# Pre-norm gated delta-rule attention layer followed by a mixture of experts

A Trainium2 kernel in raw Bass, and a series of changes to it. Each change is traced through the code, then its result is given.

Every compute engine walks the same Python list `STEPS`, the tensor engine, ScalarE and VectorE running `prepare` for group `a` beside `finish` for the group before it, with loops over the middle groups. A group has 24 channel tiles (eight heads each of k, q and v). A tile passes from the tensor engine's `project` into one of two `pj` PSUM banks, through ScalarE's `evacuate` and `products`, GpSimd's `add` and VectorE's `first` and `last`, using `raw`, `tapA` and `tapB` slots in a ring of four. The other steps build the decay matrices, invert the triangular blocks, update the state `S` and apply the gate and output projection; a second phase computes the expert layer. Only explicit semaphore increments and waits order the engines, and most waits are for a running count computed from the group, chunk, half or tile index.

## The inputs

The reference program's inputs, by name, type and shape:

~~~text
L0_attn_hidden_states: float32 [2, 2048, 128]
L0_attn_qkv_w: float32 [3072, 128]
L0_attn_z_w: float32 [1024, 128]
L0_attn_b_w: float32 [8, 128]
L0_attn_a_w: float32 [8, 128]
L0_attn_conv_w: float32 [3072, 1, 4]
L0_attn_dt_bias: float32 [8]
L0_attn_A_log: float32 [8]
L0_attn_norm_w: float32 [128]
L0_attn_out_w: float32 [128, 1024]
L0_ffn_W_router: float32 [128, 8]
L0_ffn_b_router: float32 [8]
L0_ffn_W1: float32 [8, 128, 512]
L0_ffn_b1: float32 [8, 512]
L0_ffn_W2: float32 [8, 512, 128]
L0_ffn_b2: float32 [8, 128]
~~~

## The kernel

This version passes the check below. Parts that the changes do not touch are left out, as marked.

~~~python
import concourse.bass as bass
from concourse import mybir
from contextlib import ExitStack
import numpy as np
def preln_delta_moe_kernel(nc, x_in, qkv_t, z_t, ab_t, conv_w, dt_bias, a_log, norm_w, out_t,
                           router_w, router_b, w1, b1, w2, b2, eye, parity_eye, low_tri, keep_in, out):
    F32, F16, I32 = mybir.dt.float32, mybir.dt.float16, mybir.dt.int32
    ALU, ACT, AX = mybir.AluOpType, mybir.ActivationFunctionType, mybir.AxisListType
    ds = bass.ds
    B, T, D = x_in.shape
    H = ab_t.shape[1] // 2
    C = 128
    NCH = B * T // C
    GC = 2
    GT = GC * C
    NG = NCH // GC
    NT = qkv_t.shape[1] // 128
    TAPS = conv_w.shape[2]
    PAD = TAPS - 1
    W = GT + PAD
    U = 2
    HU = H // U
    BLK = 32
    NB = C // BLK
    NE = router_w.shape[1]
    FF = w1.shape[2]
    NF = FF // 128
    TW = 4
    WSCALE = 64.0
    RING = 4
    ctx = ExitStack()
    with ctx:
        ctx.enter_context(nc.allow_non_contiguous_dma("layout of blocks"))
        def sb(name, shape, dt=F32):
            return ctx.enter_context(nc.sbuf_tensor(name, shape, dt))
        def sem(name):
            return ctx.enter_context(nc.semaphore(name))
# ... lines 38 to 66 left out
        def part(i, k):
            n = GC * H * C
            return area[i][:, n * k:n * k + n].rearrange("p (g h c) -> p g h c", g=GC, h=H)
# ... lines 70 to 84 left out
        S = sb("S", [128, 2, H, 128])
        rhs = sb("rhs", [128, H, C])
        Us = sb("Us", [128, H, C])
        G = sb("G", [128, H, C])
        GTs = sb("GTs", [128, H, C])
        Y32.append(GTs[:, 4:6, :].rearrange("p a b -> p (a b)").rearrange("p (h c) -> p h c", h=H))
        Y64.append(GTs[:, 0:4, :].rearrange("p a b -> p (a b)").rearrange("p (h c) -> p h c", h=H))
        ssq = sb("ssq", [128, H])
        nac = sb("nac", [128, GC, H])
# ... lines 94 to 105 left out
        qflat = qT[0].rearrange("p a b -> p (a b)")
        x_sb = kq[:, 1].rearrange("p k h t -> p (k h t)").rearrange("p (c d) -> p c d", d=D)
        vflat = vT[:, :, :].rearrange("p a b -> p (a b)")
        ab = vflat[:, 1024:1024 + NCH * 2 * H].rearrange("p (c k) -> p c k", c=NCH)
# ... lines 110 to 119 left out
        pj = [ctx.enter_context(nc.psum_tensor(f"pj{i}", [128, 512], F32)) for i in range(2)]
        kx = [ctx.enter_context(nc.psum_tensor(f"kx{i}", [128, 512], F32)) for i in range(2)]
        rc = [ctx.enter_context(nc.psum_tensor(f"rc{i}", [128, 512], F32)) for i in range(2)]
        ob = [ctx.enter_context(nc.psum_tensor(f"ob{i}", [128, 512], F32)) for i in range(2)]
        merge_banks = [ob, kx]
        def heads(bank):
            return bank[:, :].rearrange("p (h c) -> p h c", h=HU)
        scr_alpha = nc.dram_tensor("scr_alpha", (B, 128, C), F32, kind="Internal").ap()
        scr_acum = nc.dram_tensor("scr_acum", (B, 128, C), F32, kind="Internal").ap()
        scr_x2 = nc.dram_tensor("scr_x2", (128, NCH, D), F32, kind="Internal").ap()
        scr_n = nc.dram_tensor("scr_n", (GC * NB * H, BLK, BLK), F32, kind="Internal").ap()
        scr_t = nc.dram_tensor("scr_t", (GC * NB * H, BLK, BLK), F32, kind="Internal").ap()
        alpha_rows = scr_alpha.rearrange("b (c h) t -> (b c) (h t)", h=H)
        acum_rows = scr_acum.rearrange("b (c h) t -> (b c) (h t)", h=H)
        def sems(names):
            return [sem(n) for n in names.split()]
# ... lines 136 to 146 left out
        (n_out, blk_in, inv_step, inv_done, t_out, t_in, rdiag, y32_mm, y32_sb, r32_mm, r32_sb, y64_mm, y64_sb,
         r64_mm, R_ready) = sems(
            "n_out blk_in inv_step inv_done t_out t_in rdiag y32_mm y32_sb r32_mm r32_sb y64_mm y64_sb r64_mm R_ready")
        (ks_mm, rhs_ready, u_mm, u_ready, sd_mm, S_ready, o_mm, sq_done, rms_step, g_ready, gtr_mm, gt_ready, out_mm,
         x2_ready) = sems(
            "ks_mm rhs_ready u_mm u_ready sd_mm S_ready o_mm sq_done rms_step g_ready gtr_mm gt_ready out_mm x2_ready")
        x2_out, xres_in = sem("x2_out"), sems("xres_in0 xres_in1")
        (f_w1raw, f_w2, f_small, f_whi, f_wlo, f_chain, f_xt, f_xhi, f_xlo, f_lg, f_sub, f_exp, f_wt, f_wtsb, f_b2,
         f_acc, f_h_mm, f_relu, f_y_mm, f_y, f_out) = sems(
            "f_w1raw f_w2 f_small f_whi f_wlo f_chain f_xt f_xhi f_xlo f_lg f_sub f_exp f_wt f_wtsb f_b2 "
            "f_acc f_h_mm f_relu f_y_mm f_y f_out")
        block = ctx.enter_context(nc.Block())
        def rsqrt_step(s, v, y, t):
            if s == 0:
                return nc.vector.tensor_single_scalar(t.bitcast(I32), v.bitcast(I32), 1, ALU.arith_shift_right)
            if s == 1:
                return nc.vector.tensor_scalar(y.bitcast(I32), t.bitcast(I32), -1.0, float(0x5F3759DF), ALU.mult, ALU.add)
            if s % 3 == 2:
                return nc.vector.tensor_tensor(t, y, y, ALU.mult)
            if s % 3 == 0:
                return nc.vector.scalar_tensor_tensor(out=t, in0=t, scalar=-0.5, in1=v, op0=ALU.mult, op1=ALU.mult)
            return nc.vector.scalar_tensor_tensor(out=y, in0=t, scalar=1.5, in1=y, op0=ALU.add, op1=ALU.mult)
        RSQ = 2 + 3 * 3
        HALVES = GC * U
        order = [H + h for h in range(H)] + list(range(H)) + [2 * H + h for h in range(H)]
        INV = 2 * BLK
        RMS = 1 + RSQ
        def woven(*lists):
            return [x[i] for i in range(max(map(len, lists))) for x in lists if i < len(x)]
        def tiles(n0, n1, fill=()):
            out, fill, slots = [], list(fill), 2 * (n1 - n0)
            per = -(-len(fill) // slots) if fill else 0
            for n in range(n0, n1):
                for k, step in enumerate((("first", n + 1), ("last", n))):
                    if k == 0:
                        out.append(("conv", n))
                    out += [step] + fill[:per]
                    fill = fill[per:]
            return out
        def inv(s0, s1):
            return [("inv", s) for s in range(s0, s1)]
        def rms(c):
            return [("rms", c, s) for s in range(RMS)]
        STEPS = ([("begin",)] + tiles(0, 2) + [("ks", 0)] + tiles(2, 3) + [("rdiag",), ("merge", 0)] + tiles(3, 4)
                 + [("scan", 0)] + tiles(4, 5) + [("merge", 1)] + tiles(5, 7) + [("merge", 2)] + tiles(7, 8)
                 + [("scan", 1), ("merge", 3)] + tiles(8, 9) + [("kk", 0), ("u", 0), ("kk", 1)] + tiles(9, 10)
                 + [("sd", 0)] + tiles(10, 11) + [("scale", 0), ("ks", 1), ("o", 0)] + tiles(11, 12)
                 + [("ktr", 0), ("u", 1)] + tiles(12, 14) + [("sd", 1)] + tiles(14, 15, inv(0, 2) + rms(0))
                 + [("g", 0), ("scale", 1)] + tiles(15, 17, inv(2, 14)) + [("out", 0), ("o", 1), ("ktr", 1)]
                 + tiles(17, 18, inv(14, 22)) + woven(rms(1), inv(22, 22 + RMS)) + [("g", 1)]
                 + tiles(18, 20, inv(22 + RMS, 52)) + [("out", 1)] + tiles(20, 22, inv(52, INV))
                 + [("z", 0), ("kq", 0)] + tiles(22, 23) + [("z", 1)] + tiles(23, 24) + [("kq", 1), ("vtr", 0), ("vtr", 1)])
        KX_USES = [(s, c) for s, *arg in STEPS if s in ("kk", "g", "ktr", "kq", "vtr") for c in arg]
        KX_TAKEN = {"kk": n_ready, "ktr": kd_ready, "kq": at_ready, "vtr": v_ready, "g": gt_ready}
        RMS_STEPS = 1 + RSQ
        f32n = lambda v: float(np.float32(v))
        ATANH = [f32n(1.0 / (2 * k + 1)) for k in range(9)]
        def column(g, c):
            return g * GT + (g // (NG // B)) * PAD + PAD + C * c
        def xflat(t):
            return t[:, :, :].rearrange("p b t -> p (b t)")
        def xtile(t, i):
            return xflat(t)[:, ds(i * (TW * C) + (i // (T // (TW * C))) * PAD + PAD, TW * C)]
        def bc(ap, shape):
            return ap.to_broadcast(shape)
        CHAIN_PREP = (2 + RMS_STEPS) * (NCH // TW) + 19
        F_PER = 2 + RMS_STEPS + 9
        w2_sb = area[0][:, :].rearrange("p (e f d) -> p e f d", e=NE, f=NF)
        w1raw = area[1][:, :].rearrange("p (e n) -> p e n", e=NE)
        w1h = area[2][:, :].bitcast(F16)
# ... lines 217 to 227 left out
        def _(sp):
            for dst, src in ((ident, eye), (par_eye32, parity_eye), (tri, low_tri), (keep, keep_in),
# ... lines 230 to 232 left out
                             (alog, bc(a_log.rearrange("(o h) -> o h", o=1), [128, H]))):
                sp.dma_start(dst[tuple(slice(None) for _ in dst.shape)], src).then_inc(s_const, 16)
            xt = x_in.rearrange("b (c p) d -> p (b c) d", p=128)
            for i in range(4):
# ... lines 237 to 247 left out
            def scales(a):
                for c in range(GC):
                    sp.wait_ge(s_scr, 32)
                    sp.wait_ge(decay_done, a * GC + c + 1)
                    sp.dma_start(alpha_b[:, c, :, :].rearrange("p h t -> p (h t)"),
                                 bc(alpha_rows[ds(a * GC + c, 1), :], [128, H * C])).then_inc(alpha_in[c], 16)
                    sp.wait_ge(s_scr, 32)
                    sp.wait_ge(aq_ready, a * GC + c + 1)
                    sp.wait_ge(scale_ready, a * GC + c + 1)
                    sp.dma_start(acum_b[:, c, :, :].rearrange("p h t -> p (h t)"),
                                 bc(acum_rows[ds(a * GC + c, 1), :], [128, H * C])).then_inc(acum_in[c], 16)
            def blocks_out(a):
                for c in range(GC):
                    sp.wait_ge(n_ready, a * HALVES + U * c + 2)
                    for b in range(NB):
                        q = (c * NB + b) * H
                        sp.dma_start(scr_n[q:q + H].rearrange("h i j -> i h j"),
                                     Nm[BLK * b:BLK * b + BLK, c, :, BLK * b:BLK * b + BLK]).then_inc(n_out, 16)
                sp.wait_ge(inv_done, a + 1)
                sp.wait_ge(n_out, a * (16 * GC * NB) + 16 * GC * NB)
                for par in range(2):
                    sp.dma_start(blkN[64 * par:64 * par + 64, :, :], scr_n).then_inc(blk_in, 16)
            def inverses_in(a):
# ... lines 271 to 277 left out
                for c in range(GC):
                    for b in range(NB):
                        q = (c * NB + b) * H
                        r = slice(BLK * b, BLK * b + BLK)
                        dst = T64[r, c, :, r] if b < 2 else T32[r, c, :, :]
                        sp.dma_start(dst, scr_t[q:q + H].rearrange("h i j -> i h j")).then_inc(t_in, 16)
            def x_load(g):
                for c in range(GC):
                    sp.wait_ge(s_scr, 32)
                    sp.wait_ge(x2_out, g * (16 * GC) + 16)
                    sp.dma_start(xres[:, c, :], xt[:, ds(g * GC + c, 1), :].rearrange("p a d -> p (a d)")
                                 ).then_inc(xres_in[c], 16)
            def x2_store(g, c):
                sp.wait_ge(s_scr, 32)
                sp.wait_ge(x2_ready, g * GC + c + 2)
                sp.dma_start(scr_x2[:, ds(g * GC + c, 1), :].rearrange("p a d -> p (a d)"), xres[:, c, :]).then_inc(x2_out, 16)
            def joined(g):
                scales(g + 1)
                x_load(g)
                blocks_out(g + 1)
                x2_store(g, 0)
                inverses_in(g + 1)
                x2_store(g, 1)
# ... lines 301 to 326 left out
        def _(pool):
# ... lines 328 to 332 left out
            pool.sem_inc(aq_ready, GC)
            pool.wait_ge(s_const, 128)
            pool.wait_ge(s_g, 1)
            def stages(a, par):
                def diag(c):
                    pool.wait_ge(decay_done, a * GC + c + GC)
                    nc.gpsimd.tensor_tensor(
                        beta_d[:, :, :], bc(ident[:, :].rearrange("p (o c) -> p o c", o=1), [128, H, C]),
                        bc(beta[:, ds(a * GC + c, 1), :].rearrange("p o (h u) -> p (o h) u", u=1), [128, H, C]),
                        ALU.mult).then_inc(diag_ready, 1)
                def add(n):
                    pool.wait_ge(prod_ready, a * NT + n + 1)
                    nc.gpsimd.tensor_tensor(tapA[:, n % RING, :], tapA[:, n % RING, :], tapB[:, n % RING, :],
                                            ALU.add).then_inc(sum_ready, 1)
                for step, *arg in STEPS:
                    if step == "begin":
                        diag(0)
                        add(0)
                    elif step == "conv" and arg[0] + 1 < NT:
                        add(arg[0] + 1)
                    elif step == "scan" and arg[0] == 0:
                        diag(1)
                    elif step == "kq":
                        c, = arg
                        pool.wait_ge(acum_in[c], a * 16 + 16)
                        pool.wait_ge(kq_ready, a * HALVES + U * c + 2)
                        qc = qT[par][:, :, C * c:C * c + C]
                        nc.gpsimd.tensor_tensor(qc, qc, acum_b[:, c, :, :], ALU.mult).then_inc(aq_ready, 1)
            stages(0, 0)
            with pool.Fori(0, (NG - 1) // 2) as i:
                stages(2 * i + 1, 1)
                stages(2 * i + 2, 0)
            stages(NG - 1, 1)
        @block.scalar
        def _(act):
            act.wait_ge(s_wraw, 80)
            for dst, src in ((wq_hi[:, 0:2048], kflat), (wq_hi[:, 2048:3072], qflat[:, 0:1024]),
                             (wz_hi[:, :], qflat[:, 1024:2048]), (wab_hi[:, :], vflat[:, 0:16])):
# ... lines 371 to 391 left out
            act.sem_inc(sq_done, U)
            def prepare(step, arg, a):
                def evacuate(n):
                    act.wait_ge(proj_ready, a * NT + n + 1)
                    act.wait_ge(conv_done, a * NT + n + 1)
                    nc.scalar.activation(raw[:, n % RING, 0:W], pj[n % 2][:, 0:W], ACT.Copy,
                                         scale=1.0 / WSCALE).then_inc(raw_ready, 1)
                def products(n):
                    t = order[n]
                    act.wait_ge(raw_ready, a * NT + n + 1)
                    nc.scalar.activation(tapB[:, n % RING, :], raw[:, n % RING, 2:2 + GT], ACT.Copy,
                                         scale=taps[:, t, 2:3])
                    nc.scalar.activation(tapA[:, n % RING, :], raw[:, n % RING, 3:3 + GT], ACT.Copy,
                                         scale=taps[:, t, 3:4]).then_inc(prod_ready, 1)
                if step == "begin":
                    evacuate(0)
                    evacuate(1)
                    products(0)
                elif step == "conv":
                    n, = arg
                    if n + 2 < NT:
                        evacuate(n + 2)
                    if n + 1 < NT:
                        products(n + 1)
                elif step == "vtr":
                    c, = arg
                    for u in range(U):
                        act.wait_ge(vtr_ready, a * HALVES + U * c + u + 1)
                        nc.scalar.activation(V[:, c, HU * u:HU * u + HU, :], heads(kx[u]), ACT.Copy).then_inc(v_ready, 1)
                elif step == "z":
                    c, = arg
                    for u in range(U):
                        act.wait_ge(z_mm, a * HALVES + U * c + u + 1)
                        nc.scalar.activation(zg[:, c, HU * u:HU * u + HU, :], heads(pj[u]), ACT.Tanh,
                                             scale=0.5 / WSCALE).then_inc(z_tanh, 1)
            def finish(step, arg, g):
                if step == "merge":
                    hop, = arg
                    for c in range(GC):
                        k = g * GC + c
                        y_bank, r_bank = merge_banks[c]
                        if hop == 0:
# ... lines 434 to 443 left out
                        elif hop == 2:
                            act.wait_ge(y64_mm, k + 1)
                            nc.scalar.activation(Y64[c][64:128], y_bank[64:128, :].rearrange("p (h c) -> p h c", h=H),
                                                 ACT.Copy).then_inc(y64_sb, 1)
                        else:
                            act.wait_ge(r64_mm, k + 1)
                            nc.scalar.activation(R[0:64, c, :, 64:128], r_bank[0:64, :].rearrange("p (h c) -> p h c", h=H),
# ... lines 451 to 456 left out
                elif step == "o":
                    c, = arg
                    for u in range(U):
                        act.wait_ge(o_mm, g * HALVES + U * c + u + 1)
                        act.wait_ge(sq_done, g * HALVES + U * c + u + U)
                        for h in range(HU):
                            last = nc.scalar.activation(G[:, HU * u + h, :], heads(ob[u])[:, h, :], ACT.Square,
                                                        accum_out=ssq[:, HU * u + h:HU * u + h + 1])
                        last.then_inc(sq_done, 1)
                elif step == "g":
                    c, = arg
# ... lines 468 to 470 left out
            def stages(g, a):
                for step, *arg in STEPS:
                    if g is not None:
                        finish(step, arg, g)
                    if a is not None:
                        prepare(step, arg, a)
            stages(None, 0)
            with act.Fori(0, (NG - 1) // 2) as i:
                stages(2 * i, 2 * i + 1)
                stages(2 * i + 1, 2 * i + 2)
            stages(NG - 2, NG - 1)
            stages(NG - 1, None)
            for e in range(NE):
                act.wait_ge(f_w1raw, 16 * NE)
# ... lines 485 to 503 left out
        def _(dve):
            count = [0]
            def link(ins, base=0):
                count[0] += 1
                ins.then_inc(s_chain, 1)
                dve.wait_ge(s_chain, base + count[0])
# ... lines 510 to 521 left out
            PER = 2 + RMS_STEPS
# ... lines 523 to 561 left out
            for k in range(7, 0, -1):
                link(nc.vector.scalar_tensor_tensor(out=tmp[3], in0=tmp[3], scalar=ATANH[k], in1=tmp[2],
                                                    op0=ALU.add, op1=ALU.mult))
            link(nc.vector.scalar_tensor_tensor(out=tmp[3], in0=tmp[3], scalar=1.0, in1=tmp[1], op0=ALU.add, op1=ALU.mult))
            link(nc.vector.tensor_scalar(tmp[3], tmp[3], 2.0, None, ALU.mult))
            link(nc.vector.scalar_tensor_tensor(out=tmp[0], in0=tmp[0], scalar=0.0, in1=tmp[3], op0=ALU.max, op1=ALU.add))
            dve.wait_ge(s_nexp, 1)
            nc.vector.tensor_tensor(v3(tmp[0]), v3(tmp[0]),
# ... lines 570 to 575 left out
            nc.vector.memset(rows0[:, :, 0:1], 0.0)
            nc.vector.tensor_tensor_scan(crow[:, 0, :], rows[:, 0, :], zrow, 1.0, ALU.mult, ALU.add)
            nc.vector.tensor_tensor_scan(crow[:, 1, :], rows[:, 1, :], zrow, 1.0, ALU.mult, ALU.add).then_inc(s_crow, 1)
            dve.wait_ge(s_scr, 32)
            dve.wait_ge(s_ncum, 1)
# ... lines 581 to 586 left out
            dve.sem_inc(x2_ready, 1)
            dve.sem_inc(S_ready, U)
            dve.sem_inc(g_ready, U)
            def half(t, c, u):
                return t[:, c, HU * u:HU * u + HU, :]
            def prepare(step, arg, g, a, par):
                if step == "begin":
                    step, arg = "first", [0]
                if step == "first" and arg[0] < NT:
                    n, = arg
                    dve.wait_ge(sum_ready, a * NT + n + 1)
                    nc.vector.scalar_tensor_tensor(out=tapB[:, n % RING, :], in0=raw[:, n % RING, 1:1 + GT],
                                                   scalar=taps[:, order[n], 1:2], in1=tapA[:, n % RING, :],
                                                   op0=ALU.mult, op1=ALU.add).then_inc(conv_mid, 1)
                elif step == "last":
                    n, = arg
                    dst = (kT[par], qT[par], vT)[n // H]
                    dve.wait_ge(conv_mid, a * NT + n + 1)
                    nc.vector.scalar_tensor_tensor(out=dst[:, n % H, :], in0=raw[:, n % RING, 0:GT],
                                                   scalar=taps[:, order[n], 0:1], in1=tapB[:, n % RING, :],
                                                   op0=ALU.mult, op1=ALU.add).then_inc(conv_done, 1)
                elif step == "scan":
                    c, = arg
                    dve.wait_ge(alpha_in[c], a * 16 + 16)
                    dve.wait_ge(diag_ready, a * GC + c + 1)
                    nc.vector.tensor_tensor_scan(decay[:, c, :, :].rearrange("p h c -> p (h c)"),
                                                 alpha_b[:, c, :, :].rearrange("p h c -> p (h c)"),
                                                 beta_d[:, :, :].rearrange("p h c -> p (h c)"),
                                                 0.0, ALU.mult, ALU.add).then_inc(decay_done, 1)
                elif step == "kk":
                    c, = arg
                    for u in range(U):
                        dve.wait_ge(kk_ready, a * HALVES + U * c + u + 1)
                        dve.wait_ge(decay_done, a * GC + c + 1 + GC)
                        nc.vector.tensor_tensor(half(Nm, c, u), heads(kx[u]), half(decay, c, u),
                                                ALU.mult).then_inc(n_ready, 1)
                elif step == "inv":
                    s, = arg
                    if s:
                        dve.wait_ge(inv_step, a * (INV - 1) + s)
                    if s == 0:
                        ins = nc.vector.tensor_copy(blkT[:, :, :], par_eye[:, :, :])
                    elif s == 1:
                        dve.wait_ge(blk_in, a * 32 + 32)
                        ins = nc.vector.memset(blkN[:, :, :].rearrange("p a b -> p (a b)")[:, 0:BLK * BLK:BLK + 1], -1.0)
                    else:
                        j = BLK - 1 - s // 2
                        r0, wd = (j + 1) // 2, BLK - j
                        nr = BLK // 2 - r0
                        if s % 2 == 0:
                            ins = nc.vector.tensor_tensor(prod[:, 0:nr, 0:wd], blkT[:, r0:, j:],
                                                          bc(blkN[:, j:j + 1, j:], [128, nr, wd]), ALU.mult)
                        else:
                            ins = nc.vector.tensor_reduce(blkT[:, r0:, j:j + 1], prod[:, 0:nr, 0:wd], AX.X, ALU.add,
                                                          negate=True)
                    ins.then_inc(inv_step if s < INV - 1 else inv_done, 1)
                elif step == "scale":
                    c, = arg
                    if g is not None:
                        dve.wait_ge(S_ready, g * HALVES + U * c + 2 + U)
                    dve.wait_ge(acum_in[c], a * 16 + 16)
                    end = keep[:, ds(a, 1)] if c == GC - 1 else 1.0
                    nc.vector.tensor_scalar(kd_scale[:, c, :], decay[:, c, :, C - 1], end, None, ALU.mult)
                    nc.vector.tensor_scalar(a_end[:, c, :], acum_b[:, c, :, C - 1], end, None, ALU.mult)
                    nc.vector.tensor_copy(nac[:, c, :], neg_acum[:, ds(a * GC + c, 1), :].rearrange("p a h -> p (a h)")
                                          ).then_inc(scale_ready, 1)
                elif step == "ktr":
                    c, = arg
                    for u in range(U):
                        dve.wait_ge(ktr_ready, a * HALVES + U * c + u + 1)
                        dve.wait_ge(scale_ready, a * GC + c + 1 + GC)
                        sc = kd_scale[:, c, HU * u:HU * u + HU].rearrange("p (h o) -> p h o", o=1)
                        nc.vector.tensor_tensor(half(kd, c, u), heads(kx[u]), bc(sc, [128, HU, C]),
                                                ALU.mult).then_inc(kd_ready, 1)
                elif step == "kq":
                    c, = arg
                    for u in range(U):
                        dve.wait_ge(kq_ready, a * HALVES + U * c + u + 1)
                        nc.vector.tensor_tensor(half(AT, c, u), heads(kx[u]), half(decay, c, u),
                                                ALU.mult).then_inc(at_ready, 1)
                elif step == "z":
                    c, = arg
                    for u in range(U):
                        dve.wait_ge(z_tanh, a * HALVES + U * c + u + 1)
                        nc.vector.scalar_tensor_tensor(out=half(zg, c, u), in0=half(zg, c, u), scalar=1.0,
                                                       in1=heads(pj[u]), op0=ALU.add, op1=ALU.mult).then_inc(zg_ready, 1)
            def finish(step, arg, g):
                if step == "rdiag":
                    dve.wait_ge(t_in, g * (16 * GC * NB) + 16 * GC * NB)
                    for c in range(GC):
                        for b in range(NB):
                            r = slice(BLK * b, BLK * b + BLK)
                            ins = nc.vector.transpose(R[r, c, :, r], T64[r, c, :, r] if b < 2 else T32[r, c, :, :])
                        ins.then_inc(rdiag, 1)
                elif step == "ks":
                    c, = arg
                    for u in range(U):
                        dve.wait_ge(ks_mm, g * HALVES + U * c + u + 1)
                        dve.wait_ge(v_ready, g * HALVES + U * c + u + 1)
                        for h in range(HU):
                            hh = HU * u + h
                            ins = nc.vector.scalar_tensor_tensor(out=rhs[:, hh, :], in0=heads(rc[u])[:, h, :],
                                                                 scalar=nac[:, c, hh:hh + 1], in1=V[:, c, hh, :],
                                                                 op0=ALU.mult, op1=ALU.add)
                        ins.then_inc(rhs_ready, 1)
                elif step == "sd":
                    c, = arg
                    for u in range(U):
                        dve.wait_ge(sd_mm, g * HALVES + U * c + u + 1)
                        for h in range(HU):
                            hh = HU * u + h
                            ins = nc.vector.scalar_tensor_tensor(out=S[:, 1 - c, hh, :], in0=S[:, c, hh, :],
                                                                 scalar=a_end[:, c, hh:hh + 1],
                                                                 in1=heads(rc[u])[:, h, :],
                                                                 op0=ALU.mult, op1=ALU.add)
                        ins.then_inc(S_ready, 1)
                elif step == "rms":
                    c, s = arg
                    if s == 0:
                        dve.wait_ge(sq_done, g * HALVES + U * c + 2 + U)
                        ins = nc.vector.tensor_scalar(rs[:, 0, 0:H], ssq[:, :], 1.0 / C, 1e-6, ALU.mult, ALU.add)
                    else:
                        dve.wait_ge(rms_step, (g * GC + c) * RMS + s)
                        ins = rsqrt_step(s - 1, rs[:, 0, 0:H], rs[:, 1, 0:H], rs[:, 2, 0:H])
                    ins.then_inc(rms_step, 1)
                elif step == "g":
                    c, = arg
                    dve.wait_ge(rms_step, (g * GC + c) * RMS + RMS)
                    for u in range(U):
                        for h in range(HU):
# ... lines 717 to 721 left out
                elif step == "out":
                    c, = arg
                    dve.wait_ge(xres_in[c], g * 16 + 16)
                    dve.wait_ge(out_mm, g * GC + c + 1)
                    nc.vector.tensor_tensor(xres[:, c, :], ob[0][:, 0:D], xres[:, c, :], ALU.add).then_inc(x2_ready, 1)
            def stages(g, a, par):
                for step, *arg in STEPS:
                    if g is not None:
                        finish(step, arg, g)
                    if a is not None:
                        prepare(step, arg, g, a, par)
# ... lines 733 to 746 left out
            with dve.Fori(0, NCH // TW) as i:
# ... lines 748 to 777 left out
                nc.vector.tensor_tensor(acc[:, :, :], kx[0][:, :].rearrange("p (a b) -> p a b", b=D), xs,
                                        ALU.add).then_inc(f_acc, 1)
                for e in range(NE):
                    dve.wait_ge(f_y_mm, i * NE + e + 3)
                    if e == 0:
                        dve.wait_ge(f_acc, i * 3 + 3)
                    else:
                        dve.wait_ge(f_y, i * NE + e + 1)
                    dst = xs if e == NE - 1 else acc[:, :, :]
                    py = rc[e % 2][:, :].rearrange("p (a b) -> p a b", b=D)
                    for j in range(TW):
                        ins = nc.vector.scalar_tensor_tensor(
                            out=x_sb[:, ds(i * TW + j, 1), :].rearrange("p a d -> p (a d)") if e == NE - 1 else acc[:, j, :],
                            in0=py[:, j, :], scalar=wts[:, j, e:e + 1],
                            in1=acc[:, j, :], op0=ALU.mult, op1=ALU.add)
                    ins.then_inc(f_y, 1)
        @block.tensor
        def _(pe):
            mm, tr = nc.tensor.matmul, nc.tensor.transpose
            def carry(o):
                mm(o, wab_hi[:, :], wab_hi[:, :], start=True, stop=True)
# ... lines 799 to 824 left out
            def wait_kx(step, c, u, g, a):
                k = KX_USES.index((step, c)) - 1
                while True:
                    kind, c0 = KX_USES[k]
                    if k < 0:
                        if g is not None:
                            pe.wait_ge(R_ready, g * GC + GC)
                        return
                    if (g if kind == "g" else a) is not None:
                        pe.wait_ge(KX_TAKEN[kind], (g if kind == "g" else a) * HALVES
                                   + U * c0 + u + 1 + (HALVES if kind == "g" else 0))
                        return
                    k -= 1
            def prepare(step, arg, g, a, par):
                def project(n):
                    t = order[n]
                    if n >= 2:
                        pe.wait_ge(raw_ready, a * NT + n - 1)
                    else:
                        pe.wait_ge(zg_ready, a * HALVES + U * (GC - 1) + n + 1)
                    w = slice(128 * t, 128 * t + 128)
                    cols = ds(column(a, 0) - PAD, W)
                    o = pj[n % 2][:, 0:W]
                    mm(o, wq_hi[:, w], xflat(xn_hi)[:, cols], start=True, stop=False)
                    mm(o, wq_lo[:, w], xflat(xn_hi)[:, cols], start=False, stop=False)
                    mm(o, wq_hi[:, w], xflat(xn_lo)[:, cols], start=False, stop=True).then_inc(proj_ready, 1)
                def by_head(c, u, lhs, rhs_, done, need):
                    pe.wait_ge(conv_done, a * NT + need + RING)
                    wait_kx(step, c, u, g, a)
                    for h in range(HU):
                        hh = HU * u + h
                        o = heads(kx[u])[:, h, :]
                        cs = slice(C * c, C * c + C)
                        if rhs_ is None:
                            ins = tr(o, lhs[:, hh, cs], ident[:, :])
                        else:
                            ins = mm(o, lhs[:, hh, cs], rhs_[:, hh, cs], start=True, stop=True)
                    ins.then_inc(done, 1)
                if step == "begin":
                    for n in range(3):
                        project(n)
                elif step == "conv" and arg[0] + 3 < NT:
                    project(arg[0] + 3)
                elif step == "kk":
                    for u in range(U):
                        by_head(arg[0], u, kT[par], kT[par], kk_ready, H)
                elif step == "ktr":
                    for u in range(U):
                        by_head(arg[0], u, kT[par], None, ktr_ready, H)
                elif step == "kq":
                    for u in range(U):
                        by_head(arg[0], u, kT[par], qT[par], kq_ready, 2 * H)
                elif step == "vtr":
                    for u in range(U):
                        by_head(arg[0], u, vT, None, vtr_ready, 3 * H)
                elif step == "z":
                    c, = arg
                    for u in range(U):
                        if c == 0:
                            pe.wait_ge(raw_ready, a * NT + NT - 1 + u)
                        else:
                            pe.wait_ge(zg_ready, a * HALVES + U * (c - 1) + u + 1 + HALVES)
                        cols = ds(column(a, c), C)
# ... lines 888 to 892 left out
            def merge(g, c, hop):
                k = g * GC + c
                y_bank, r_bank = merge_banks[c]
                if hop == 0:
                    pe.wait_ge(t_in, g * (16 * GC * NB) + 16 * GC * NB)
                    pe.wait_ge(rdiag, k + 1)
                    if c == 0:
                        pe.wait_ge(x2_ready, k + 1)
                    else:
                        pe.wait_ge(v_ready, g * HALVES + HALVES)
                    carry(y_bank[0:2 * H, 0:2 * H])
# ... lines 904 to 919 left out
                elif hop == 2:
# ... lines 921 to 925 left out
                    ins.then_inc(y64_mm, 1)
                else:
                    pe.wait_ge(y64_sb, k + 1)
                    carry(r_bank[96:96 + 2 * H, 0:2 * H])
# ... lines 930 to 933 left out
            def finish(step, arg, g, a, par):
# ... lines 935 to 937 left out
                elif step == "ks":
                    c, = arg
                    for u in range(U):
                        pe.wait_ge(S_ready, g * HALVES + U * c + u + 1)
                        for h in range(HU):
                            hh = HU * u + h
# ... lines 944 to 993 left out
            def stages(g, a, par):
                for step, *arg in STEPS:
                    if g is not None:
                        finish(step, arg, g, a, par)
                    if a is not None:
                        prepare(step, arg, g, a, par)
# ... lines 1000 to 1018 left out
                def up(e):
                    for f in range(NF):
                        n = e * NF + f
                        if n >= 2:
                            pe.wait_ge(f_relu, i * (NE * NF) + n - 1)
                        w = slice(128 * f, 128 * f + 128)
                        mm(pj[f % 2][:, :], w1_hi[:, e, w], x2_hi[:, :], start=True, stop=False)
                        mm(pj[f % 2][:, :], w1_lo[:, e, w], x2_hi[:, :], start=False, stop=False)
                        mm(pj[f % 2][:, :], w1_hi[:, e, w], x2_lo[:, :], start=False, stop=True).then_inc(f_h_mm, 1)
                def down(e):
                    pe.wait_ge(f_relu, i * (NE * NF) + e * NF + NF)
                    if e >= 2:
                        pe.wait_ge(f_y, i * NE + e)
                    for j in range(TW):
                        for f in range(NF):
                            ins = mm(rc[e % 2][:, D * j:D * j + D], hbuf[:, e % 2, f, C * j:C * j + C],
                                     w2_sb[:, e, f, :], start=(f == 0), stop=(f == NF - 1))
                    ins.then_inc(f_y_mm, 1)
# ... lines 1037 to 1049 left out
def kernel(**inputs):
# ... lines 1051 to 1054 left out
    NGROUPS, PER = 16, 8
# ... lines 1056 to 1086 left out
    for name, v in laid:
        v = np.ascontiguousarray(v)
        arrays[f"in_{name}"] = v
        args.append(nc.dram_tensor(f"in_{name}", v.shape, mybir.dt.from_np(v.dtype), kind="ExternalInput").ap())
    shape = a["attn_hidden_states"].shape
    args.append(nc.dram_tensor("out_0", shape, mybir.dt.float32, kind="ExternalOutput").ap())
# ... lines 1093 to 1096 left out
~~~

## The check

Each version is built for the chip and then run in the instruction-level simulator with its race detector on. The run must end, and the outputs must be finite and agree with the reference within bounds. A version can fail by a data race (a PSUM bank conflict among them), a semaphore race, a deadlock, NaN or inf, wrong values, a read of memory that it has not written, or a refusal by the build. The simulator fills memory that was never written with NaN and refuses most reads of bytes that still belong to an earlier tile.

## Change 1, to the kernel above

~~~diff
--- before.py
+++ after.py
@@ -168,20 +168,17 @@
             return nc.vector.scalar_tensor_tensor(out=y, in0=t, scalar=1.5, in1=y, op0=ALU.add, op1=ALU.mult)
         RSQ = 2 + 3 * 3
         HALVES = GC * U
-        order = [H + h for h in range(H)] + list(range(H)) + [2 * H + h for h in range(H)]
+        order = [H + h for h in range(H)] + [2 * H + h for h in range(H)] + list(range(H))
         INV = 2 * BLK
         RMS = 1 + RSQ
         def woven(*lists):
             return [x[i] for i in range(max(map(len, lists))) for x in lists if i < len(x)]
         def tiles(n0, n1, fill=()):
-            out, fill, slots = [], list(fill), 2 * (n1 - n0)
-            per = -(-len(fill) // slots) if fill else 0
+            out, fill = [], list(fill)
+            per = -(-len(fill) // (2 * (n1 - n0)))
             for n in range(n0, n1):
-                for k, step in enumerate((("first", n + 1), ("last", n))):
-                    if k == 0:
-                        out.append(("conv", n))
-                    out += [step] + fill[:per]
-                    fill = fill[per:]
+                out += [("conv", n), ("first", n + 1)] + fill[:per] + [("last", n)] + fill[per:2 * per]
+                fill = fill[2 * per:]
             return out
         def inv(s0, s1):
             return [("inv", s) for s in range(s0, s1)]
~~~

The change puts the v tiles before the q tiles in `order` and rewrites `tiles` to emit each tile's steps and fill without the inner loop. Two things are to be checked: whether `tiles` still emits the same step sequence, also with an empty `fill`, and whether the buffer that `last` picks with `(kT[par], qT[par], vT)[n // H]` matches the channels that `order[n]` names.

With an empty `fill`, `per` is 0 divided by `2 * (n1 - n0)`, so both slices are empty and a tile gives `("conv", n)`, `("first", n + 1)`, `("last", n)`. With a fill, the old inner loop took `per` entries after `first` and the next `per` after `last`. The new line takes `fill[:per]` and `fill[per:2 * per]` at the same two places and then drops `2 * per`. The step sequence is unchanged.

`STEPS` runs to tile 23, so `H` is 8. `project(n)` picks weight columns by `t = order[n]`, and `products`, `first` and `last` pick their taps by `order[n]`. For n = 8 to 15 that is now 16 to 23, the v channels; for n = 16 to 23 it is 0 to 7, the q channels.

The destination goes by position instead: `(kT[par], qT[par], vT)[n // H]` puts v channels in `qT[par]` and q channels in `vT`. Semaphores count positions, so nothing stalls. `kq` then multiplies `kT[par]` with v, `vtr` turns q into `V`, and the values are wrong.

Verdict: it gives wrong values.

Result: the version gave wrong values.

~~~text
output 0 (2, 2048, 128): relative error 1.421e-01 (under 2e-2 is asked for); farthest at (1, 1198, 127): -1.381528615951538 for 0.5854979753494263
~~~

## Change 2, to the kernel above

~~~diff
--- before.py
+++ after.py
@@ -348,8 +348,9 @@
                     if step == "begin":
                         diag(0)
                         add(0)
-                    elif step == "conv" and arg[0] + 1 < NT:
-                        add(arg[0] + 1)
+                        add(1)
+                    elif step == "conv" and arg[0] + 2 < NT:
+                        add(arg[0] + 2)
                     elif step == "scan" and arg[0] == 0:
                         diag(1)
                     elif step == "kq":
~~~

The change makes the GpSimd engine issue its tap sums one tile earlier, with `add(1)` in `begin` and `add(n + 2)` at `conv` n. Two things are to be checked: whether `prod_ready` reaches each earlier wait without needing a later `diag_ready` or `aq_ready` from GpSimd, and whether the `tapA` and `tapB` slots that `add` touches have no reader left from the tile `RING` before.

Two GpSimd orders change: `add(5)`, now at `conv` 3, precedes `diag(1)`, and `add(23)`, at `conv` 21, precedes `kq` 0. `add(5)` needs `products(5)`, at ScalarE's `conv` 4 behind `evacuate(6)`. That wants `project(6)`, from the tensor engine's `conv` 3, and `conv_done`, whose count runs `RING` ahead as `by_head` shows, so `last(2)`. Both stand before `("scan", 1)`, which awaits the second `diag_ready`. `add(23)` needs `products(23)` at ScalarE's `conv` 22, behind `z` 0. There the tensor engine waits for `a * NT + NT - 1 + u`, posted by `evacuate(22)` and `evacuate(23)` at `conv` 20 and 21. `aq_ready` from `kq` 0 gates the next group's `acum_b` load. Both waits end.

`add(n)` still waits for `a * NT + n + 1` of `prod_ready`. `products(n)` follows `raw_ready` of `evacuate(n)`, which waited for `last(n - 4)`. That `last` read `tapB` after `conv_mid`, hence after `first(n - 4)` read `tapA`. All readers of the slot, `add(n - 4)` before `first(n - 4)` included, are finished before `products` refills it and `add` updates it.

Verdict: it passes the check.

Result: the version passed the check.

## Change 3, to the kernel above

~~~diff
--- before.py
+++ after.py
@@ -194,8 +194,8 @@
                  + [("ktr", 0), ("u", 1)] + tiles(12, 14) + [("sd", 1)] + tiles(14, 15, inv(0, 2) + rms(0))
                  + [("g", 0), ("scale", 1)] + tiles(15, 17, inv(2, 14)) + [("out", 0), ("o", 1), ("ktr", 1)]
                  + tiles(17, 18, inv(14, 22)) + woven(rms(1), inv(22, 22 + RMS)) + [("g", 1)]
-                 + tiles(18, 20, inv(22 + RMS, 52)) + [("out", 1)] + tiles(20, 22, inv(52, INV))
-                 + [("z", 0), ("kq", 0)] + tiles(22, 23) + [("z", 1)] + tiles(23, 24) + [("kq", 1), ("vtr", 0), ("vtr", 1)])
+                 + tiles(18, 20, inv(22 + RMS, 52)) + [("out", 1)] + tiles(20, 21, inv(52, INV)) + [("z", 0)]
+                 + tiles(21, 22) + [("kq", 0)] + tiles(22, 23) + [("z", 1)] + tiles(23, 24) + [("kq", 1), ("vtr", 0), ("vtr", 1)])
         KX_USES = [(s, c) for s, *arg in STEPS if s in ("kk", "g", "ktr", "kq", "vtr") for c in arg]
         KX_TAKEN = {"kk": n_ready, "ktr": kd_ready, "kq": at_ready, "vtr": v_ready, "g": gt_ready}
         RMS_STEPS = 1 + RSQ
@@ -861,10 +861,10 @@
                             ins = mm(o, lhs[:, hh, cs], rhs_[:, hh, cs], start=True, stop=True)
                     ins.then_inc(done, 1)
                 if step == "begin":
-                    for n in range(3):
+                    for n in range(4):
                         project(n)
-                elif step == "conv" and arg[0] + 3 < NT:
-                    project(arg[0] + 3)
+                elif step == "conv" and arg[0] + 4 < NT:
+                    project(arg[0] + 4)
                 elif step == "kk":
                     for u in range(U):
                         by_head(arg[0], u, kT[par], kT[par], kk_ready, H)
~~~

The change moves `("z", 0)` ahead of tile 21 and lets the tensor engine project four tiles ahead. Two things are to be checked: whether `pj[n % 2]` has been evacuated before each earlier `project(n)` writes it, and whether the `raw_ready` counts awaited in `z` 0 come from `evacuate` calls that ScalarE issues before its own `z_mm` waits.

`project(n)` for n at least 2 waits for `raw_ready` at `a * NT + n - 1`, the count of `evacuate(n - 2)`, the tile that last used `pj[n % 2]`. At `conv` n, `project(n + 4)` therefore needs `evacuate(n + 2)`, which ScalarE issues at the same `conv`. `project(3)` in `begin` needs `evacuate(1)`, also in `begin`. The banks are evacuated in time.

`("z", 0)` now stands between tile 20 and tile 21. ScalarE's `conv` 20 issues `evacuate(22)`, making 23 `raw_ready` counts in the group; `evacuate(23)` belongs to `conv` 21. In `z` 0 the tensor engine waits for `a * NT + NT - 1 + u`: 23 counts for u = 0, which are there, and 24 for u = 1.

ScalarE reaches `z` 0 before `conv` 21 and waits there for `z_mm` at `a * HALVES + 2`. The second half's matmuls stand behind the tensor engine's wait for count 24. Count 24 comes from `evacuate(23)`, which stands behind ScalarE's `z_mm` wait. The circle closes in the first group.

Verdict: it deadlocks.

Result: the version deadlocked.

~~~text
DeadlockException: Deadlock detected!
simulate(): machine quiescent with 25 timeline(s) still parked — deadlock:
  core 0 I-1073: parked on SemWait { wait: SyncWait { sync_type: semaphore, id: 146, ant_name: Some("z_mm"), wait_mode: sem_ge_imm, wait_value: Some(2), wait_reg: None }, receive_overhead_ns: 8 }
  core 0 I-1075: parked on DeviceAcquire { device: Engine { engine: Activation, component: WAIT_STAGE }, role: OTHER, parts: DeviceParts { mask: 65535, mode: 0 } }
  core 0 I-138: parked on SemWait { wait: SyncWait { sync_type: semaphore, id: 143, ant_name: Some("aq_ready"), wait_mode: sem_ge_reg, wait_value: None, wait_reg: Some("SP_tmp_128") }, receive_overhead_ns: 0 }
[cut]
~~~

## Change 4, on top of change 2

~~~diff
--- before.py
+++ after.py
@@ -194,8 +194,8 @@
                  + [("ktr", 0), ("u", 1)] + tiles(12, 14) + [("sd", 1)] + tiles(14, 15, inv(0, 2) + rms(0))
                  + [("g", 0), ("scale", 1)] + tiles(15, 17, inv(2, 14)) + [("out", 0), ("o", 1), ("ktr", 1)]
                  + tiles(17, 18, inv(14, 22)) + woven(rms(1), inv(22, 22 + RMS)) + [("g", 1)]
-                 + tiles(18, 20, inv(22 + RMS, 52)) + [("out", 1)] + tiles(20, 22, inv(52, INV))
-                 + [("z", 0), ("kq", 0)] + tiles(22, 23) + [("z", 1)] + tiles(23, 24) + [("kq", 1), ("vtr", 0), ("vtr", 1)])
+                 + tiles(18, 20, inv(22 + RMS, 52)) + [("out", 1)] + tiles(20, 21, inv(52, INV)) + [("z", 0)]
+                 + tiles(21, 22) + [("kq", 0)] + tiles(22, 23) + [("z", 1)] + tiles(23, 24) + [("kq", 1), ("vtr", 0), ("vtr", 1)])
         KX_USES = [(s, c) for s, *arg in STEPS if s in ("kk", "g", "ktr", "kq", "vtr") for c in arg]
         KX_TAKEN = {"kk": n_ready, "ktr": kd_ready, "kq": at_ready, "vtr": v_ready, "g": gt_ready}
         RMS_STEPS = 1 + RSQ
@@ -862,10 +862,10 @@
                             ins = mm(o, lhs[:, hh, cs], rhs_[:, hh, cs], start=True, stop=True)
                     ins.then_inc(done, 1)
                 if step == "begin":
-                    for n in range(3):
+                    for n in range(4):
                         project(n)
-                elif step == "conv" and arg[0] + 3 < NT:
-                    project(arg[0] + 3)
+                elif step == "conv" and arg[0] + 4 < NT:
+                    project(arg[0] + 4)
                 elif step == "kk":
                     for u in range(U):
                         by_head(arg[0], u, kT[par], kT[par], kk_ready, H)
~~~

The change schedules `("z", 0)` one tile earlier, and issues `project` four tiles ahead, with GpSimd's `add` already two ahead. Two things are to be checked: whether ScalarE posts every `raw_ready` count that the tensor engine's `z` 0 needs before it waits on `z_mm`, and whether the `prod_ready` counts awaited by the last `add` calls remain reachable.

ScalarE's `conv` n still issues `evacuate(n + 2)` and then `products(n + 1)`. Up to `("z", 0)`, now directly after tile 20, its last calls are `evacuate(22)` and `products(21)`. That gives 23 `raw_ready` and 22 `prod_ready` counts in the group. The tensor engine has issued `project(23)` at `conv` 19 and enters `z` 0, where u = 0 waits for `a * NT + NT - 1`, which is 23, and u = 1 for 24.

For u = 1 ScalarE waits for `z_mm` at `a * HALVES + 2`. The matmuls behind that count follow the tensor engine's wait for 24. The twenty-fourth count is posted by `evacuate(23)`, in ScalarE's `conv` 21, after the `z_mm` wait. Each engine holds what the other needs.

GpSimd's `add(22)`, at `conv` 20, waits for `prod_ready` at `a * NT + 23`; `products(22)` stands in ScalarE's `conv` 21, and `products(23)`, wanted by `add(23)`, in `conv` 22. Neither comes. GpSimd stops as a consequence: the circle itself runs between ScalarE and the tensor engine.

Verdict: it deadlocks.

Result: the version deadlocked.

~~~text
DeadlockException: Deadlock detected!
simulate(): machine quiescent with 26 timeline(s) still parked — deadlock:
  core 0 I-1073: parked on SemWait { wait: SyncWait { sync_type: semaphore, id: 146, ant_name: Some("z_mm"), wait_mode: sem_ge_imm, wait_value: Some(2), wait_reg: None }, receive_overhead_ns: 8 }
  core 0 I-1075: parked on DeviceAcquire { device: Engine { engine: Activation, component: WAIT_STAGE }, role: OTHER, parts: DeviceParts { mask: 65535, mode: 0 } }
  core 0 I-138: parked on SemWait { wait: SyncWait { sync_type: semaphore, id: 143, ant_name: Some("aq_ready"), wait_mode: sem_ge_reg, wait_value: None, wait_reg: Some("SP_tmp_128") }, receive_overhead_ns: 0 }
[cut]
~~~

## Change 5, on top of change 2

~~~diff
--- before.py
+++ after.py
@@ -194,8 +194,8 @@
                  + [("ktr", 0), ("u", 1)] + tiles(12, 14) + [("sd", 1)] + tiles(14, 15, inv(0, 2) + rms(0))
                  + [("g", 0), ("scale", 1)] + tiles(15, 17, inv(2, 14)) + [("out", 0), ("o", 1), ("ktr", 1)]
                  + tiles(17, 18, inv(14, 22)) + woven(rms(1), inv(22, 22 + RMS)) + [("g", 1)]
-                 + tiles(18, 20, inv(22 + RMS, 52)) + [("out", 1)] + tiles(20, 22, inv(52, INV))
-                 + [("z", 0), ("kq", 0)] + tiles(22, 23) + [("z", 1)] + tiles(23, 24) + [("kq", 1), ("vtr", 0), ("vtr", 1)])
+                 + tiles(18, 20, inv(22 + RMS, 52)) + [("out", 1)] + tiles(20, 21, inv(52, INV)) + [("z", 0)]
+                 + tiles(21, 22) + [("kq", 0)] + tiles(22, 23) + [("z", 1)] + tiles(23, 24) + [("kq", 1), ("vtr", 0), ("vtr", 1)])
         KX_USES = [(s, c) for s, *arg in STEPS if s in ("kk", "g", "ktr", "kq", "vtr") for c in arg]
         KX_TAKEN = {"kk": n_ready, "ktr": kd_ready, "kq": at_ready, "vtr": v_ready, "g": gt_ready}
         RMS_STEPS = 1 + RSQ
@@ -408,12 +408,14 @@
                     evacuate(0)
                     evacuate(1)
                     products(0)
+                    evacuate(2)
+                    products(1)
                 elif step == "conv":
                     n, = arg
+                    if n + 3 < NT:
+                        evacuate(n + 3)
                     if n + 2 < NT:
-                        evacuate(n + 2)
-                    if n + 1 < NT:
-                        products(n + 1)
+                        products(n + 2)
                 elif step == "vtr":
                     c, = arg
                     for u in range(U):
@@ -862,10 +864,10 @@
                             ins = mm(o, lhs[:, hh, cs], rhs_[:, hh, cs], start=True, stop=True)
                     ins.then_inc(done, 1)
                 if step == "begin":
-                    for n in range(3):
+                    for n in range(4):
                         project(n)
-                elif step == "conv" and arg[0] + 3 < NT:
-                    project(arg[0] + 3)
+                elif step == "conv" and arg[0] + 4 < NT:
+                    project(arg[0] + 4)
                 elif step == "kk":
                     for u in range(U):
                         by_head(arg[0], u, kT[par], kT[par], kk_ready, H)
~~~

The change moves `("z", 0)` earlier and runs `project`, `evacuate` and `products` each one tile further ahead. Two things are to be checked: whether the `conv_done` wait in `evacuate(n + 3)` can be met and leaves its `raw` slot without readers, and whether `evacuate(NT - 1)` precedes ScalarE's `z_mm` waits, so that the tensor engine's `raw_ready` waits in `z` 0 end.

`evacuate(n + 3)` waits for `conv_done` at `a * NT + n + 4`. That count runs `RING` = 4 ahead, as `by_head`'s `a * NT + need + RING` shows, so the wait means `last(n - 1)`. VectorE issues `last(n - 1)` after `first(n)`, which needs `add(n)` and so `products(n)`; GpSimd and ScalarE issue these at their own `conv` n - 2, or in `begin` for n below 2, before `conv` n. The wait can be met. Slot `(n + 3) % RING` held tile n - 1. `products(n - 1)` read it before `prod_ready`, `first` before `conv_mid`, and `last` before `conv_done`, so its readers are finished.

`evacuate(23)` is issued at `conv` 20, and `("z", 0)` follows tile 20. Its input `project(23)` is issued at the tensor engine's `conv` 19 and waits for `raw_ready` 22, posted by `evacuate(21)` at ScalarE's `conv` 18. `last(19)` precedes tile 20. In `z` 0 the tensor engine awaits counts 23 and 24, from `evacuate(22)` and `evacuate(23)`. ScalarE issued both before its `z_mm` waits, so both `z` halves proceed and `conv` 21 follows. `kq` 0 keeps its place among the `kx` uses, and its `conv_done` wait means `last(15)`, which is long past. `products(n)` still follows `evacuate(n)` and so `last(n - 4)`, which frees its `tapA` and `tapB` slots.

Verdict: it passes the check.

Result: the version passed the check.
